# A change to a kernel

A Trainium2 kernel in Tile for eight cores. Each change is traced through the code before it is run; then its result is given, and at the end why.

## The inputs

From the reference program:

~~~python
kernel_name = 'mk_early_fusion_d1_tok_img512_r4_ea23ac'
~~~

The reference program's inputs, by name, type and shape, before any split over the cores:

~~~text
x: bfloat16 [32, 3, 224, 224]
txt: bfloat16 [32, 77, 128]
L0_tok_w: bfloat16 [128, 768]
L0_tok_b: bfloat16 [128]
L0_attn_w_qkv: bfloat16 [384, 128]
L0_attn_b_qkv: bfloat16 [384]
L0_attn_w_pre: bfloat16 [8, 8]
L0_attn_w_post: bfloat16 [8, 8]
L0_attn_w_out: bfloat16 [128, 128]
L0_attn_b_out: bfloat16 [128]
L0_ffn_Wg: bfloat16 [128, 8]
L0_ffn_W1: bfloat16 [8, 128, 512]
L0_ffn_b1: bfloat16 [8, 512]
L0_ffn_W2: bfloat16 [8, 512, 128]
L0_ffn_b2: bfloat16 [8, 128]
L0_ffn_ln_g: bfloat16 [128]
L0_ffn_ln_b: bfloat16 [128]
L0_ffn_out_g: bfloat16 [128]
L0_ffn_out_b: bfloat16 [128]
~~~

## The kernel

This version passes the check below.

~~~python
from contextlib import ExitStack
import ml_dtypes
import numpy as np
import concourse.bass as bass
from concourse import mybir
from concourse.libnrt import (
    PhysicalAddress,
    get_dma_mask_from_physical,
    logical_to_physical_core_id,
)
F32 = mybir.dt.float32
BF16 = mybir.dt.bfloat16
ALU = mybir.AluOpType
ACTF = mybir.ActivationFunctionType
PSUM = bass.MemoryType.PSUM
NB = 4
T = 273
TP = 276
NTOK = NB * T
IC = 91
NH = 8
JL = 17
EPS = 1e-5
SHIFT = 40.0
ZLO = 1e-25
CH = [(c * 128, min(128, NTOK - c * 128)) for c in range(9)]
GROUPS = [(0, 4), (4, 9)]
SENDS = [(0, 4), (4, 7), (7, 9)]
PREPS = [(0, 2), (2, 4), (4, 6), (6, 9)]
C_I, C_R, C_G, C_M = 0, 128, 256, 384
C_N = 388
def input_shard_spec():
    core = ("core_a", "core_b", "hbm")
    return {"x": (core, None, None, None), "txt": (core, None, None)}
def _rope_tables():
    inv = (1.0 / 10000.0 ** (np.arange(0, 16, 4, dtype=np.float32) / np.float32(16))).astype(np.float32)
    n = np.arange(T)
    loc = (n % 64).astype(np.float32)
    chk = (n // 64).astype(np.float32)
    tab = np.zeros((128, 2, T), np.float32)
    for p in range(128):
        dd = p % 16
        ang = (loc if dd < 8 else chk) * inv[dd % 4]
        tab[p, 0] = np.cos(ang)
        tab[p, 1] = np.sin(ang)
    return tab
def _consts():
    m = np.zeros((128, C_N), np.float32)
    m[np.arange(128), C_I + np.arange(128)] = 1.0
    for p in range(128):
        if p % 8 < 4:
            m[p + 4, C_R + p] = -1.0
        else:
            m[p - 4, C_R + p] = 1.0
        m[p // 16, C_G + p] = 1.0
        m[p, C_M + p // 32] = 1.0
    return m.astype(ml_dtypes.bfloat16)
def kernel(tc, ins, outs):
    nc = tc.nc
    ins = {k: v[tuple(slice(None) for _ in v.shape)] for k, v in ins.items()}
    out = outs[0][:, :, :]
    V, A, P, PE, SP = nc.vector, nc.scalar, nc.gpsimd, nc.tensor, nc.sync
    rope_d = nc.inline_tensor(_rope_tables(), name="rope_tab")
    cst_d = nc.inline_tensor(_consts(), name="const_tab")
    es = ExitStack()
    with es:
        const = es.enter_context(tc.tile_pool(name="const", bufs=1))
        big = es.enter_context(tc.tile_pool(name="big", bufs=1))
        work = es.enter_context(tc.tile_pool(name="work", bufs=2))
        ppool = es.enter_context(tc.tile_pool(name="ppool", bufs=10))
        small = es.enter_context(tc.tile_pool(name="small", bufs=4))
        dram = es.enter_context(tc.tile_pool(name="dram", bufs=1, space=bass.MemoryType.DRAM))
        psU = es.enter_context(tc.tile_pool(name="psU", bufs=2, space=PSUM))
        ps1 = ExitStack()
        psL = ps1.enter_context(tc.tile_pool(name="psL", bufs=3, space=PSUM))
        psM = ps1.enter_context(tc.tile_pool(name="psM", bufs=3, space=PSUM))
        cst = const.tile([128, C_N], BF16, name="cst")
        tokw_n = const.tile([128, 768], BF16, name="tokw_n")
        xs = [big.tile([96, 14, 224], BF16, name=f"xs{b}") for b in range(NB)]
        def load_x(b, engs):
            src = ins["x"][b].rearrange("c (hp py) w -> c py hp w", py=16)
            for c in range(3):
                engs[c].dma_start(out=xs[b][c * 16 : (c + 1) * 16], in_=src[c])
                engs[c].dma_start(out=xs[b][48 + c * 16 : 64 + c * 16, :, 0:223], in_=src[c][:, :, 1:224])
        SP.dma_start(out=cst[:], in_=cst_d[:, :])
        A.dma_start(out=tokw_n[:], in_=ins["L0_tok_w"])
        load_x(0, (SP, A, SP))
        vecs = const.tile([8, 128], BF16, name="vecs")
        A.dma_start(out=vecs[0:1], in_=ins["L0_tok_b"].unsqueeze(0))
        A.dma_start(out=vecs[1:4], in_=ins["L0_attn_b_qkv"].rearrange("(s c) -> s c", s=3))
        txt16 = const.tile([98, NB, 128], BF16, name="txt16")
        P.memset(txt16[:], 0.0)
        P.dma_start(out=txt16[0:77], in_=ins["txt"].rearrange("b t d -> t b d"))
        wqkv_n = const.tile([128, 3, 128], BF16, name="wqkv_n")
        SP.dma_start(out=wqkv_n[:], in_=ins["L0_attn_w_qkv"].rearrange("(s c) d -> c s d", s=3))
        rope = const.tile([128, 2, T], F32, name="rope")
        SP.dma_start(out=rope[:], in_=rope_d[:, :, :])
        wpp = const.tile([8, 2, 8], BF16, name="wpp")
        P.dma_start(out=wpp[:, 0], in_=ins["L0_attn_w_pre"])
        P.dma_start(out=wpp[:, 1], in_=ins["L0_attn_w_post"])
        wpost_bc = const.tile([128, 8, 8], BF16, name="wpost_bc")
        P.dma_start(out=wpost_bc[:], in_=ins["L0_attn_w_post"].flatten().partition_broadcast(128).rearrange("p (g h) -> p g h", g=8))
        P.dma_start(out=vecs[4:5], in_=ins["L0_ffn_ln_g"].unsqueeze(0))
        P.dma_start(out=vecs[5:6], in_=ins["L0_ffn_ln_b"].unsqueeze(0))
        load_x(1, (SP, A, SP))
        load_x(2, (P, A, P))
        load_x(3, (P, SP, P))
        wout_n = const.tile([128, 128], BF16, name="wout_n")
        SP.dma_start(out=wout_n[:], in_=ins["L0_attn_w_out"])
        rows_bc = const.tile([128, 3, 128], BF16, name="rows_bc")
        bout1 = const.tile([1, 128], BF16, name="bout1")
        SP.dma_start(out=bout1[:], in_=ins["L0_attn_b_out"].unsqueeze(0))
        ones1 = const.tile([1, 128], BF16, name="ones1")
        P.memset(ones1[:], 1.0)
        SP.dma_start(out=rows_bc[:, 1], in_=ins["L0_ffn_out_g"].partition_broadcast(128))
        SP.dma_start(out=rows_bc[:, 2], in_=ins["L0_ffn_out_b"].partition_broadcast(128))
        wg16 = const.tile([128, 8], BF16, name="wg16")
        SP.dma_start(out=wg16[:], in_=ins["L0_ffn_Wg"])
        b1_n = const.tile([8, 512], BF16, name="b1_n")
        SP.dma_start(out=b1_n[:], in_=ins["L0_ffn_b1"])
        b2_n = const.tile([8, 128], BF16, name="b2_n")
        SP.dma_start(out=b2_n[:], in_=ins["L0_ffn_b2"])
        W1 = big.tile([128, 8, 512], BF16, name="W1")
        W2 = big.tile([128, 8, 4, 128], BF16, name="W2")
        for q in range(2):
            SP.dma_start(out=W1[:, 4 * q : 4 * q + 4], in_=ins["L0_ffn_W1"][4 * q : 4 * q + 4].rearrange("e d h -> d e h"))
            SP.dma_start(out=W2[:, 4 * q : 4 * q + 4], in_=ins["L0_ffn_W2"][4 * q : 4 * q + 4].rearrange("e (p c) d -> p e c d", c=4))
        ident = cst[:, C_I : C_I + 128]
        identf = const.tile([128, 128], F32, name="identf")
        V.tensor_copy(identf[:], ident)
        nhalf = const.tile([128, 8], F32, name="nhalf")
        V.memset(nhalf[:], -0.5)
        neg_shift = const.tile([128, 1], F32, name="neg_shift")
        V.memset(neg_shift[:], -SHIFT)
        KL = [big.tile([128, 2, 4, 32], BF16, name=f"KL{i}") for i in range(NB)]
        v1_all = big.tile([128, NB, 2, 129], BF16, name="v1_all")
        vl_all = big.tile([128, NB, 4, 129], BF16, name="vl_all")
        v1s = [v1_all[:, i] for i in range(NB)]
        vls = [vl_all[:, i] for i in range(NB)]
        xls = [big.tile([128, 4, 32], BF16, name=f"xls{i}") for i in range(NB)]
        kg_all = big.tile([128, NB * 8, TP], BF16, name="kg_all")
        qr_all = big.tile([128, NB, TP], BF16, name="qr_all")
        kgs = [kg_all[:, 8 * i : 8 * i + 8] for i in range(NB)]
        qrs = [qr_all[:, i] for i in range(NB)]
        rz_all = big.tile([IC, NB, 3, 8], F32, name="rz_all")
        for i in range(NB):
            V.memset(KL[i][:], 0.0)
            V.memset(xls[i][:], 0.0)
            V.memset(v1s[i][:, :, 128:129], 1.0)
            V.memset(vls[i][:], 0.0)
            V.tensor_copy(vls[i][:, :, 128:129], cst[:, C_M : C_M + 4].unsqueeze(2))
        iota8 = const.tile([128, 8], F32, name="iota8")
        P.iota(iota8[:], pattern=[[1, 8]], base=0, channel_multiplier=0, allow_small_or_imprecise_dtypes=True)
        h = big.tile([98, NB, 3, 128], F32, name="h")
        for b in range(NB):
            (A.copy if b == 0 else P.tensor_copy)(h[:, b, 2], txt16[:, b])
        tokw = const.tile([96, 8, 128], BF16, name="tokw")
        tokw_r = const.tile([128, 8, 2, 48], BF16, name="tokw_r")
        tw = tokw_n[:].rearrange("e (k q x) -> e q x k", q=8, x=2)
        V.tensor_copy(tokw_r[:, 0:4], tw[:, 0:4])
        V.tensor_copy(tokw_r[:, 4:8], tw[:, 4:8])
        tw = tokw_r[:].rearrange("e q x k -> e q (x k)")
        for q in range(2):
            ps = psL.tile([96, 4, 128], F32, name="ps_tokw", tag="L")
            for i in range(4):
                PE.matmul(ps[:, i], lhsT=tw[:, q * 4 + i], rhs=ident, start=True, stop=True)
            V.tensor_copy(tokw[:, q * 4 : q * 4 + 4], ps[:])
        ps = psU.tile([128, 512], F32, name="ps_vec", tag="U")
        PE.matmul(ps[:, 0:4], lhsT=vecs[0:4], rhs=ident[0:4, 0:4], start=True, stop=True)
        vcol = const.tile([128, 4], F32, name="vcol")
        V.tensor_copy(vcol[:], ps[:, 0:4])
        def weight_prep():
            vcol16 = const.tile([128, 4], BF16, name="vcol16")
            V.tensor_copy(vcol16[:], vcol[:])
            wT = const.tile([128, 5, 128], BF16, name="wT")
            ps = psL.tile([128, 512], F32, name="ps_w", tag="L")
            for s in range(2):
                PE.matmul(ps[:, s * 256 : s * 256 + 256], lhsT=wqkv_n[:, s], rhs=cst[:, 0:256], start=True, stop=True)
            A.copy(wT[:, 0:4], ps[:].rearrange("p (s c) -> p s c", s=4))
            ps = psL.tile([128, 512], F32, name="ps_w2", tag="L")
            PE.matmul(ps[:, 0:128], lhsT=wqkv_n[:, 2], rhs=ident, start=True, stop=True)
            A.copy(wT[:, 4], ps[:, 0:128])
            wexp = const.tile([8, 8, 16], BF16, name="wexp")
            P.tensor_copy(wexp[:], wpp[:, 0].unsqueeze(2).to_broadcast([8, 8, 16]))
            ps = psU.tile([128, 512], F32, name="ps_wp", tag="U")
            PE.matmul(ps[:, 0:2], lhsT=cst[:, C_R : C_R + 128], rhs=vcol16[:, 1:3], start=True, stop=True)
            PE.matmul(ps[:, 8:16], lhsT=wexp[:].rearrange("g h d -> g (h d)"), rhs=ident[0:8, 0:8], start=True, stop=True)
            PE.matmul(ps[:, 16:24], lhsT=cst[0:8, C_G : C_G + 128], rhs=wpp[:, 1], start=True, stop=True)
            brot = const.tile([128, 2], F32, name="brot")
            V.tensor_copy(brot[:], ps[:, 0:2])
            wpg = const.tile([128, 8], F32, name="wpg")
            V.tensor_scalar(wpg[:], ps[:, 8:16], 0.25, None, op0=ALU.mult)
            wpt = const.tile([128, 8], F32, name="wpt")
            spost = const.tile([128, 1], F32, name="spost")
            V.tensor_scalar(wpt[:], ps[:, 16:24], 1.0, 0.0, op0=ALU.mult, op1=ALU.add, accum_out=spost[:])
            aob = const.tile([128, 1], F32, name="aob")
            V.tensor_tensor(aob[:], spost[:], vcol[:, 3:4], op=ALU.mult)
            return wT, brot, wpg, aob
        h_d = dram.tile([NTOK, 128], F32, name="h_d")
        h_r = big.tile([128, 9, 128], F32, name="h_r")
        aoT = big.tile([128, NTOK], BF16, name="aoT")
        def prep(b):
            pe_ps = psM.tile([128, 14, 14], F32, name="pe_ps", tag="m")
            xv = xs[b][:].rearrange("k hp (wp px) -> k hp wp px", px=16)
            for q in range(8):
                PE.matmul(pe_ps[:], lhsT=tokw[:, q], rhs=xv[:, :, :, 2 * q], start=(q == 0), stop=(q == 7))
            hT = work.tile([128, 196], F32, name="hT")
            A.activation(hT[:], pe_ps[:].rearrange("p a b -> p (a b)"), ACTF.Identity, bias=vcol[:, 0:1])
            st = small.tile([98, 3, 6], F32, name="st")
            mv = small.tile([98, 3, 2], F32, name="mv")
            V.bn_stats(st[:, 2], h[:, b, 2])
            yield
            V.bn_aggr(mv[:, 2], st[:, 2])
            yield
            ht_ps = psM.tile([98, 2, 128], F32, name="ht_ps", tag="m")
            for c in range(2):
                mark[b] = PE.transpose(ht_ps[:, c], hT[:, c * 98 : c * 98 + 98], identf[:])
            (V.tensor_copy if b == 0 else A.copy)(h[:, b, 0:2], ht_ps[:])
            yield
            yield
            V.bn_stats(st[:, 0], h[:, b, 0])
            yield
            V.bn_stats(st[:, 1], h[:, b, 1])
            yield
            for c in range(2):
                V.bn_aggr(mv[:, c], st[:, c])
            yield
            ve = small.tile([98, 3, 1], F32, name="ve")
            V.tensor_scalar(ve[:], mv[:, :, 1:2], EPS, None, op0=ALU.add)
            rs = small.tile([98, 3, 1], F32, name="rs")
            P.tensor_tensor(rs[:], ve[:], nhalf[0:98, 0:3].unsqueeze(2), op=ALU.pow)
            rows = h_d[b * T : b * T + 196].rearrange("(c p) d -> p c d", c=2)
            SP.dma_start(out=rows, in_=h[:, b, 0:2])
            SP.dma_start(out=h_d[b * T + 196 : (b + 1) * T], in_=h[0:77, b, 2])
            yield
            yield
            yield
            xn = work.tile([98, 3, 128], BF16, name="xn")
            nb = small.tile([98, 3, 1], F32, name="nb")
            V.scalar_tensor_tensor(nb[:], mv[:, :, 0:1], -1.0, rs[:], op0=ALU.mult, op1=ALU.mult)
            yield
            for c in range(3):
                if b == 0 and c < 2:
                    V.tensor_scalar(xn[:, c], h[:, b, c], rs[:, c], nb[:, c], op0=ALU.mult, op1=ALU.add)
                else:
                    A.activation(xn[:, c], h[:, b, c], ACTF.Identity, bias=nb[:, c], scale=rs[:, c])
            yield
            yield
            xT_ps = psM.tile([128, 294], BF16, name="xT_ps", tag="m")
            for c in range(3):
                PE.transpose(xT_ps[:, c * 98 : c * 98 + 98], xn[:, c], ident[0:98, 0:98])
            xT = work.tile([128, 294], BF16, name="xT")
            A.copy(xT[:, 0:T], xT_ps[:, 0:T])
            P.tensor_copy(xls[b][:, :, 0:JL], xT[:, 256:T].unsqueeze(1).to_broadcast([128, 4, JL]))
            yield "half"
            qp = {}
            t = {}
            def mm(s, r):
                qp[s, r] = psM.tile([128, T], F32, name="q_ps", tag="m")
                mark[f"q{b}"] = PE.matmul(qp[s, r][:], lhsT=wT[:, 2 * s + r], rhs=xT[:, 0:T], start=True, stop=True)
            def rot(s, r):
                tt = work.tile([128, T], F32, name=f"t{s}{r}")
                bias = vcol[:, 1 + s : 2 + s] if r == 0 else brot[:, s : s + 1]
                V.scalar_tensor_tensor(tt[:], qp[s, r][:], bias, rope[:, r], op0=ALU.add, op1=ALU.mult)
                t[s, r] = tt
            mm(1, 0)
            mm(1, 1)
            yield
            rot(1, 0)
            yield
            rot(1, 1)
            mm(0, 0)
            yield
            kr = work.tile([128, T], F32, name="kr")
            ksum = small.tile([128, 1], F32, name="ksum")
            V.scalar_tensor_tensor(kr[:], t[1, 0][:], 1.0, t[1, 1][:], op0=ALU.mult, op1=ALU.add, accum_out=ksum[:])
            mm(0, 1)
            yield
            rot(0, 0)
            yield
            kmean = small.tile([128, 1], F32, name="kmean")
            V.tensor_scalar(kmean[:], ksum[:], -1.0 / T, None, op0=ALU.mult)
            kg = kgs[b]
            dve_g = (0, 1, 4, 5) if b == 0 else ()
            def kgen(half, eng):
                for g in range(4 * half, 4 * half + 4):
                    if (eng is V) == (g in dve_g):
                        eng.tensor_scalar(kg[:, g, 0:T], kr[:], kmean[:], wpg[:, g : g + 1], op0=ALU.add, op1=ALU.mult)
                if eng is P:
                    mark[f"kl{b}"] = P.tensor_copy(KL[b][:, half, :, 0:JL], kg[:, 4 * half : 4 * half + 4, 256:T])
            rot(0, 1)
            v_ps = psM.tile([128, 3, 128], F32, name="v_ps", tag="m")
            for c in range(2):
                PE.matmul(v_ps[:, c], lhsT=xT[:, c * 128 : c * 128 + 128], rhs=wT[:, 4], start=True, stop=True)
            PE.matmul(v_ps[:, 2], lhsT=xls[b][:].rearrange("p h j -> p (h j)"), rhs=wT[:, 4], start=True, stop=True)
            if b == 0:
                kgen(0, V)
            kgen(0, P)
            yield
            qr = qrs[b]
            (V if b == 0 else P).tensor_tensor(qr[:, 0:T], t[0, 0][:], t[0, 1][:], op=ALU.add)
            if b == 0:
                kgen(1, V)
            kgen(1, P)
            A.copy(v1s[b][:, :, 0:128], v_ps[:, 0:2])
            for q in range(4):
                qs = slice(32 * q, 32 * q + 32)
                A.copy(vls[b][qs, q, 0:128], v_ps[qs, 2])
            yield "end"
        TILES = [(0, 0), (0, 1), (1, 0), (1, 1), (2, 0), (2, 1), (-1, 0), (3, 0), (3, 1), (-1, 1), (4, 0), (4, 1), (5, 0), (5, 1), (6, 0), (6, 1), (7, 0), (7, 1)]
        UG = [(0, 3), (3, 6), (6, 8)]
        class Attention:
            def __init__(self, b):
                self.b = b
                self.un = work.tile([IC, 3, 8, 128], BF16, name="un")
                self.pt = work.tile([128, 18 * T], BF16, name="pt")
                self.pmap = {t: self.pt[:, i * T : i * T + T] for i, t in enumerate(TILES)}
            def A(self, k):
                b = self.b
                qr, kg = qrs[b], kgs[b]
                kl = KL[b][:].rearrange("p a h j -> p a (h j)")
                c0, c1 = 512 * k, min(512 * k + 512, 18 * T)
                L = psL.tile([128, 512], F32, name="L")
                for ti in range(c0 // T, (c1 - 1) // T + 1):
                    g, half = TILES[ti]
                    lh = kl[:, half] if g < 0 else kg[:, g, half * 128 : half * 128 + 128]
                    a, z = max(c0, ti * T), min(c1, ti * T + T)
                    PE.matmul(L[:, a - c0 : z - c0], lhsT=lh, rhs=qr[:, a - ti * T : z - ti * T], start=True, stop=True)
                A.activation(self.pt[:, c0:c1], L[:, 0 : c1 - c0], ACTF.Exp, bias=neg_shift[:])
            def U(self, gi, ic, fill=lambda: None):
                b, un, pmap = self.b, self.un, self.pmap
                v1, vl = v1s[b], vls[b]
                h0, h1 = UG[gi]
                n = h1 - h0
                isl = slice(ic * IC, ic * IC + IC)
                U = psU.tile([IC, 3, 129], F32, name="U")
                for k in range(n):
                    hh = h0 + k
                    for c in range(2):
                        PE.matmul(U[:, k], lhsT=pmap[hh, c][:, isl], rhs=v1[:, c], start=(c == 0), stop=False)
                    PE.matmul(U[:, k], lhsT=pmap[-1, hh // 4][:, isl], rhs=vl[:, hh % 4], start=False, stop=True)
                rz = rz_all[:, b, ic, h0:h1]
                V.reciprocal(rz.unsqueeze(2), U[:, 0:n, 128:129])
                fill()
                rw = small.tile([IC, 3, 8], F32, name="rw")
                wp = wpost_bc[0:IC, :, h0:h1].rearrange("p g h -> p h g")
                V.tensor_tensor(rw[:, 0:n], wp, rz.unsqueeze(2).to_broadcast([IC, n, 8]), op=ALU.mult)
                fill()
                V.tensor_tensor(
                    un[:, ic, h0:h1].rearrange("p h (g d) -> p h g d", d=16),
                    U[:, 0:n, 0:128].rearrange("p h (g d) -> p h g d", d=16),
                    rw[:, 0:n].unsqueeze(3).to_broadcast([IC, n, 8, 16]),
                    op=ALU.mult,
                )
            def ao(self):
                b, un = self.b, self.un
                ao_ps = psM.tile([128, T], F32, name="ao_ps", tag="m")
                for ic in range(3):
                    for g in range(NH):
                        PE.matmul(ao_ps[:, ic * IC : ic * IC + IC], lhsT=un[:, ic, g], rhs=ident[0:IC, 0:IC], start=(g == 0), stop=(g == NH - 1))
                A.activation(aoT[:, b * T : (b + 1) * T], ao_ps[:], ACTF.Identity, bias=aob[:])
        def unsafe_flag():
            rzf = rz_all[:].rearrange("p b c h -> p (b c h)")
            ok1 = const.tile([IC, NB * 24], F32, name="ok1")
            V.tensor_scalar(ok1[:], rzf, ZLO, None, op0=ALU.is_ge)
            ok2 = const.tile([IC, NB * 24], F32, name="ok2")
            cnt = const.tile([IC, 1], F32, name="cnt")
            V.scalar_tensor_tensor(ok2[:], rzf, 1e25, ok1[:], op0=ALU.is_le, op1=ALU.mult, accum_out=cnt[:])
            one = const.tile([IC, 1], F32, name="one")
            P.memset(one[:], 1.0)
            f_ps = psM.tile([1, 1], F32, name="f_ps", tag="m")
            PE.matmul(f_ps[:], lhsT=cnt[:], rhs=one[:], start=True, stop=True)
            flag = const.tile([1, 1], mybir.dt.int32, name="flag")
            V.tensor_scalar(flag[:], f_ps[:], IC * NB * 24 - 0.5, None, op0=ALU.is_lt)
            return nc.values_load(flag[:], min_val=0, max_val=1)
        def exact_attention():
            ac = work.tile([IC, 3, 128], F32, name="xa")
            with tc.For_i(0, NB, 1) as b:
                P.memset(ac[:], 0.0)
                with tc.For_i(0, NH, 1) as g:
                    for ic in range(3):
                        L = psL.tile([IC, T], F32, name="xL", tag="L")
                        PE.matmul(
                            L[:],
                            lhsT=qr_all[:, bass.ds(b, 1), ic * IC : ic * IC + IC].rearrange("p o t -> p (o t)"),
                            rhs=kg_all[:, bass.ds(b * 8 + g, 1), 0:T].rearrange("p o t -> p (o t)"),
                            start=True,
                            stop=True,
                        )
                        mx = small.tile([IC, 1], F32, name="xmx")
                        V.reduce_max(mx[:], L[:], axis=mybir.AxisListType.X)
                        V.tensor_scalar(mx[:], mx[:], -1.0, None, op0=ALU.mult)
                        p = work.tile([IC, T], BF16, name="xp")
                        z = small.tile([IC, 1], F32, name="xz")
                        A.activation(p[:], L[:], ACTF.Exp, bias=mx[:], accum_out=z[:])
                        V.reciprocal(z[:], z[:])
                        rw = small.tile([IC, 8], F32, name="xrw")
                        V.tensor_scalar(rw[:], wpost_bc[0:IC, :, bass.ds(g, 1)].rearrange("p a o -> p (a o)"), z[:], None, op0=ALU.mult)
                        tp = psM.tile([128, 3, 92], BF16, name="xtp", tag="m")
                        for c in range(3):
                            w = min(128, T - c * 128)
                            PE.transpose(tp[0:w, c, 0:IC], p[:, c * 128 : c * 128 + w], ident[0:IC, 0:IC])
                        pT = work.tile([128, 3, 92], BF16, name="xpT")
                        A.copy(pT[:, 0:2, 0:IC], tp[:, 0:2, 0:IC])
                        A.copy(pT[0:JL, 2, 0:IC], tp[0:JL, 2, 0:IC])
                        U = psU.tile([IC, 128], F32, name="xU", tag="U")
                        for c in range(2):
                            PE.matmul(U[:], lhsT=pT[:, c, 0:IC], rhs=v1_all[:, bass.ds(b, 1), c, 0:128].rearrange("p o t -> p (o t)"), start=(c == 0), stop=False)
                        PE.matmul(U[:], lhsT=pT[0:JL, 2, 0:IC], rhs=vl_all[0:JL, bass.ds(b, 1), 0, 0:128].rearrange("p o t -> p (o t)"), start=False, stop=True)
                        un = work.tile([IC, 128], F32, name="xun")
                        V.tensor_tensor(
                            un[:].rearrange("p (g d) -> p g d", d=16),
                            U[:].rearrange("p (g d) -> p g d", d=16),
                            rw[:].unsqueeze(2).to_broadcast([IC, 8, 16]),
                            op=ALU.mult,
                        )
                        P.tensor_tensor(ac[:, ic], ac[:, ic], un[:], op=ALU.add)
                ao_ps = psM.tile([128, T], F32, name="ao_ps", tag="m")
                for ic in range(3):
                    PE.transpose(ao_ps[:, ic * IC : ic * IC + IC], ac[:, ic], identf[0:IC, 0:IC])
                A.activation(aoT[:, bass.ds(b * T, T)], ao_ps[:], ACTF.Identity, bias=aob[:])
        xnT = big.tile([128, NTOK], BF16, name="xnT")
        h2 = big.tile([128, 9, 128], F32, name="h2")
        acc = big.tile([128, 9, 128], F32, name="acc")
        conf = big.tile([128, 9, 8], F32, name="conf")
        outsb = [big.tile([128, g1 - g0, 128], BF16, name=f"outsb{i}") for i, (g0, g1) in enumerate(SENDS)]
        recv = [dram.tile([8, CH[g1 - 1][0] + CH[g1 - 1][1] - CH[g0][0], 128], BF16, name=f"recv{i}") for i, (g0, g1) in enumerate(SENDS)]
        W1c = W1[:].rearrange("d e (p c) -> d e c p", c=4)
        og_b = rows_bc[:, 1]
        ob_b = rows_bc[:, 2]
        def ffn_weights():
            woT = const.tile([128, 128], BF16, name="woT")
            ps = psM.tile([128, 512], F32, name="ps_wo", tag="m")
            PE.matmul(ps[:, 0:128], lhsT=wout_n[:], rhs=ident, start=True, stop=True)
            A.copy(woT[:], ps[:, 0:128])
            b1c = const.tile([128, 4, 8], F32, name="b1c")
            gb = const.tile([128, 2], F32, name="gb")
            ps = psM.tile([128, 512], F32, name="ps_b1", tag="m")
            for c in range(4):
                PE.matmul(ps[:, c * 8 : c * 8 + 8], lhsT=b1_n[:].rearrange("e (p c) -> e c p", c=4)[:, c], rhs=ident[0:8, 0:8], start=True, stop=True)
            PE.matmul(ps[:, 32:34], lhsT=vecs[0:6], rhs=ident[0:6, 4:6], start=True, stop=True)
            A.copy(b1c[:], ps[:, 0:32].rearrange("p (c e) -> p c e", c=4))
            A.copy(gb[:], ps[:, 32:34])
            wgf = const.tile([128, 8], F32, name="wgf")
            with tc.issue_after(mark["kl2"].ins):
                P.tensor_copy(wgf[:], wg16[:])
            return woT, b1c, gb, wgf
        def ffn_prep(a, z):
            n = z - a
            rows = [(ci, CH[ci][0], CH[ci][1]) for ci in range(a, z)]
            pr0 = 128
            full = [r for r in rows if r[2] == 128]
            SP.dma_start(out=h_r[:, a : a + len(full)], in_=h_d[a * 128 : (a + len(full)) * 128].rearrange("(c p) d -> p c d", p=128))
            if len(full) < n:
                P.memset(h_r[:, z - 1], 0.0)
                SP.dma_start(out=h_r[0 : rows[-1][2], z - 1], in_=h_d[rows[-1][1] : NTOK])
            yield
            y_ps = psM.tile([128, n, 128], F32, name="y_ps", tag="m")
            for k, (ci, c0, pr) in enumerate(rows):
                PE.matmul(y_ps[0:pr, k], lhsT=aoT[:, c0 : c0 + pr], rhs=woT[:], start=True, stop=False)
                PE.matmul(y_ps[0:pr, k], lhsT=ones1[:, 0:pr], rhs=bout1[:], start=False, stop=True)
            yield
            yield
            if len(full) == n:
                V.tensor_tensor(h2[:, a:z], y_ps[:], h_r[:, a:z], op=ALU.add)
            else:
                V.tensor_tensor(h2[:, a : z - 1], y_ps[:, 0 : n - 1], h_r[:, a : z - 1], op=ALU.add)
                pr = rows[-1][2]
                P.tensor_copy(h2[:, z - 1], h_r[:, z - 1])
                V.tensor_tensor(h2[0:pr, z - 1], y_ps[0:pr, n - 1], h_r[0:pr, z - 1], op=ALU.add)
            yield
            st = small.tile([128, 4, 6], F32, name="st2")
            mv = small.tile([128, 4, 2], F32, name="mv2")
            for k in range(n + 1):
                if k < n:
                    V.bn_stats(st[:, k], h2[:, a + k])
                if k:
                    V.bn_aggr(mv[:, k - 1], st[:, k - 1])
                yield
            aw = small.tile([128, 2, 4], F32, name="aw")
            V.tensor_scalar(aw[:, 0, 0:n], mv[:, 0:n, 1], EPS, None, op0=ALU.add)
            yield
            rc = small.tile([128, 4], F32, name="rc")
            V.reciprocal(rc[:, 0:n], aw[:, 0, 0:n])
            yield
            V.tensor_tensor(rc[:, 0:n], rc[:, 0:n], mv[:, 0:n, 1], op=ALU.mult)
            yield
            V.tensor_scalar(aw[:, 1, 0:n], rc[:, 0:n], EPS, None, op0=ALU.add)
            rp = small.tile([128, 3, 4], F32, name="rp")
            P.tensor_tensor(rp[:, 0:2, 0:n], aw[:, :, 0:n], nhalf[:, 0 : 2 * n].rearrange("p (a n) -> p a n", a=2), op=ALU.pow)
            yield
            yield
            yield
            yield
            V.tensor_tensor(rp[:, 2, 0:n], rp[:, 0, 0:n], rp[:, 1, 0:n], op=ALU.mult)
            nm = small.tile([128, 2, 4], F32, name="nm")
            V.scalar_tensor_tensor(nm[:, 0, 0:n], mv[:, 0:n, 0], -1.0, rp[:, 0, 0:n], op0=ALU.mult, op1=ALU.mult)
            yield
            V.scalar_tensor_tensor(nm[:, 1, 0:n], mv[:, 0:n, 0], -1.0, rp[:, 2, 0:n], op0=ALU.mult, op1=ALU.mult)
            yield
            xl = work.tile([128, 4, 128], F32, name="xl")
            xc = work.tile([128, 4, 128], F32, name="xc")
            for k in range(n):
                V.tensor_scalar(xc[:, k], h2[:, a + k], rp[:, 2, k : k + 1], nm[:, 1, k : k + 1], op0=ALU.mult, op1=ALU.add)
                P.tensor_scalar(xl[:, k], h2[:, a + k], rp[:, 0, k : k + 1], nm[:, 0, k : k + 1], op0=ALU.mult, op1=ALU.add)
                yield
            xc_ps = psM.tile([128, 4, 128], F32, name="xc_ps", tag="m")
            for k in range(n):
                PE.transpose(xc_ps[:, k], xc[:, k], identf[:])
            yield
            yield
            xf = work.tile([128, 4, 128], F32, name="xf")
            V.tensor_scalar(xf[:, 0:n], xc_ps[:, 0:n], gb[:, 0:1], gb[:, 1:2], op0=ALU.mult, op1=ALU.add)
            c0, c1 = rows[0][1], rows[-1][1] + rows[-1][2]
            P.tensor_copy(xnT[:, c0:c1], xf[:].rearrange("p k t -> p (k t)")[:, 0 : c1 - c0])
            yield
            lg_ps = psM.tile([128, 4, 8], F32, name="lg_ps", tag="m")
            for k in range(n):
                PE.matmul(lg_ps[:, k], lhsT=xf[:, k], rhs=wgf[:], start=True, stop=True)
                if k % 2:
                    yield
            yield
            yield
            lg = small.tile([128, 4, 8], F32, name="lg")
            V.tensor_copy(lg[:, 0:n], lg_ps[:, 0:n])
            yield
            m8 = small.tile([128, 4, 8], F32, name="m8")
            ix = small.tile([128, 4, 8], mybir.dt.uint32, name="ix")
            for k in range(n):
                V.max(m8[:, k], lg[:, k])
            df = small.tile([128, 4, 1], F32, name="df")
            V.tensor_tensor(df[:, 0:n], m8[:, 0:n, 0:1], m8[:, 0:n, 1:2], op=ALU.subtract)
            th = small.tile([128, 4, 1], F32, name="th")
            A.activation(th[:, 0:n], df[:, 0:n], ACTF.Tanh, scale=0.5)
            cc = small.tile([128, 2, 4, 1], F32, name="cc")
            P.tensor_scalar(cc[:, 0, 0:n], th[:, 0:n], 0.5, 0.5, op0=ALU.mult, op1=ALU.add)
            P.tensor_scalar(cc[:, 1, 0:n], th[:, 0:n], -0.5, 0.5, op0=ALU.mult, op1=ALU.add)
            yield
            for k in range(n):
                V.max_index(ix[:, k], m8[:, k], lg[:, k])
            yield
            ixf = small.tile([128, 4, 2], F32, name="ixf")
            V.tensor_copy(ixf[:, 0:n], ix[:, 0:n, 0:2])
            yield
            oh = small.tile([128, 2, 4, 8], F32, name="oh")
            io = iota8[:].unsqueeze(1).to_broadcast([128, n, 8])
            for k in range(2):
                V.tensor_tensor(oh[:, k, 0:n], io, ixf[:, 0:n, k : k + 1].to_broadcast([128, n, 8]), op=ALU.is_equal)
            yield
            for k in range(2):
                V.tensor_tensor(oh[:, k, 0:n], oh[:, k, 0:n], cc[:, k, 0:n].to_broadcast([128, n, 8]), op=ALU.mult)
            yield
            V.tensor_tensor(conf[:, a:z], oh[:, 0, 0:n], oh[:, 1, 0:n], op=ALU.add)
            yield
            cT_ps = psM.tile([8, 4, 128], F32, name="cT_ps", tag="m")
            for k in range(n):
                PE.transpose(cT_ps[:, k], conf[:, a + k], identf[:])
            cT = work.tile([8, 4, 128], BF16, name="cT")
            A.copy(cT[:, 0:n], cT_ps[:, 0:n])
            yield
            yield
            a_ps = psM.tile([128, 4, 128], F32, name="a_ps", tag="m")
            for k in range(n):
                PE.matmul(a_ps[:, k], lhsT=cT[:, k], rhs=b2_n[:], start=True, stop=True)
            yield
            yield
            V.tensor_tensor(acc[:, a:z], a_ps[:, 0:n], xl[:, 0:n], op=ALU.add)
            P.tensor_tensor(h2[:, a:z], h2[:, a:z], ob_b.unsqueeze(1).to_broadcast([128, n, 128]), op=ALU.add)
            yield "end"
        def final(gi):
            a, z = SENDS[gi]
            n = z - a
            st = small.tile([128, 4, 6], F32, name="st3")
            mv = small.tile([128, 4, 2], F32, name="mv3")
            for k in range(n):
                V.bn_stats(st[:, k], acc[:, a + k])
                if k:
                    V.bn_aggr(mv[:, k - 1], st[:, k - 1])
                yield
            V.bn_aggr(mv[:, n - 1], st[:, n - 1])
            yield
            ve = small.tile([128, 4], F32, name="ve3")
            V.tensor_scalar(ve[:, 0:n], mv[:, 0:n, 1], EPS, None, op0=ALU.add)
            rs = small.tile([128, 4], F32, name="rs3")
            P.tensor_tensor(rs[:, 0:n], ve[:, 0:n], nhalf[:, 0:n], op=ALU.pow)
            yield
            zt = work.tile([128, 4, 128], F32, name="zt")
            for k in range(n):
                V.scalar_tensor_tensor(zt[:, k], acc[:, a + k], mv[:, k, 0:1], og_b, op0=ALU.subtract, op1=ALU.mult)
                yield
            for k in range(n):
                V.scalar_tensor_tensor(outsb[gi][:, k], zt[:, k], rs[:, k : k + 1], h2[:, a + k], op0=ALU.mult, op1=ALU.add)
                yield
        def ychunks(pend):
            hid, t0, e = pend[0][0:3]
            cis = [r[3] for r in pend]
            Y = psU.tile([128, 2, 128], F32, name="Y", tag="U")
            for k, ci in enumerate(cis):
                c0, pr = CH[ci]
                for c in range(4):
                    PE.matmul(Y[0:pr, k], lhsT=hid[:, c, c0 - t0 : c0 - t0 + pr], rhs=W2[:, e, c], start=(c == 0), stop=(c == 3))
            for k, ci in enumerate(cis):
                pr = CH[ci][1]
                V.scalar_tensor_tensor(acc[0:pr, ci], Y[0:pr, k], conf[0:pr, ci, e : e + 1], acc[0:pr, ci], op0=ALU.mult, op1=ALU.add)
            del pend[:]
        def pop2(pend):
            two = [pend.pop(0) for _ in range(min(2, len(pend)))]
            if two:
                ychunks(two)
        def experts(units, fill, psH, hw, pend, rate, hook=None):
            done = 0
            for e, g0, g1 in units:
                t0, t1 = CH[g0][0], CH[g1 - 1][0] + CH[g1 - 1][1]
                nt = t1 - t0
                pieces = [(0, nt)] if nt <= 512 else [(0, nt // 2), (nt // 2, nt // 2)]
                np_, w0 = len(pieces), pieces[0][1]
                hid = work.tile([128, 4, 580], BF16, name="hid", bufs=3)
                for c in range(4):
                    H = psH.tile([128, hw], F32, name="L")
                    for pi, (o, w) in enumerate(pieces):
                        PE.matmul(H[:, pi * 512 : pi * 512 + w], lhsT=W1c[:, e, c], rhs=xnT[:, t0 + o : t0 + o + w], start=True, stop=True)
                    A.activation(
                        hid[:, c, 0:nt].rearrange("p (a w) -> p a w", a=np_),
                        H[:, 0 : np_ * 512].rearrange("p (a w) -> p a w", a=np_)[:, :, 0:w0],
                        ACTF.Gelu_apprx_tanh,
                        bias=b1c[:, c, e : e + 1],
                    )
                    if c > 0:
                        pop2(pend)
                    if hook:
                        hook(done, c, fill)
                    done += c == 3
                    for _ in range(rate):
                        if fill:
                            g = fill.pop(0)
                            if next(g, "end") != "end":
                                fill.append(g)
                pend += [(hid, t0, e, ci) for ci in range(g0, g1)]
            return hid, pend
        def exact_experts(hid7):
            a, z = GROUPS[0]
            with tc.For_i(0, 7, 1) as e:
                hid = work.tile([128, 4, 512], BF16, name="xhid", bufs=1)
                for c in range(4):
                    H = psL.tile([128, 512], F32, name="L")
                    PE.matmul(H[:], lhsT=W1[:, bass.ds(e, 1)].rearrange("d o (p c) -> d (o c) p", c=4)[:, c], rhs=xnT[:, 0:512], start=True, stop=True)
                    A.activation(hid[:, c], H[:], ACTF.Gelu_apprx_tanh, bias=b1c[:, c, bass.ds(e, 1)])
                for ci in range(a, z):
                    Y = psU.tile([128, 4, 128], F32, name="Y", tag="U")
                    for c in range(4):
                        PE.matmul(Y[:, 0], lhsT=hid[:, c, ci * 128 : ci * 128 + 128], rhs=W2[:, bass.ds(e, 1), c].rearrange("p o d -> p (o d)"), start=(c == 0), stop=(c == 3))
                    V.scalar_tensor_tensor(acc[:, ci], Y[:, 0], conf[:, ci, bass.ds(e, 1)], acc[:, ci], op0=ALU.mult, op1=ALU.add)
            for c in range(4):
                H = psL.tile([128, 512], F32, name="L")
                PE.matmul(H[:], lhsT=W1c[:, 7, c], rhs=xnT[:, 0:512], start=True, stop=True)
                A.activation(hid7[:, c, 0:512], H[:], ACTF.Gelu_apprx_tanh, bias=b1c[:, c, 7:8])
        def step(gens, k=1):
            for _ in range(k):
                while gens:
                    r = next(gens[0], "end")
                    if r is not None:
                        gens.pop(0)
                    if r != "end":
                        break
        def until(g, mark):
            while next(g) != mark:
                pass
        mark = {}
        preps = [prep(b) for b in range(NB)]
        next(preps[0])
        wT, brot, wpg, aob = weight_prep()
        until(preps[0], "half")
        until(preps[0], "end")
        with tc.issue_after(mark["q0"].ins):
            next(preps[1])
        next(preps[1])
        att = [Attention(0)]
        att[0].A(0)
        next(preps[1])
        next(preps[1])
        att[0].A(1)
        for _ in range(4):
            next(preps[1])
        att[0].A(2)
        until(preps[1], "half")
        att[0].A(3)
        fq = []
        for b in range(NB):
            if b + 1 < NB:
                fq.append(preps[b + 1])
            if b + 2 < NB:
                fq.append(preps[b + 2])
            if b == 2:
                woT, b1c, gb, wgf = ffn_weights()
                fq += [ffn_prep(0, 4)]
            fill = lambda: step(fq)
            a = att[b]
            def U(g, ic):
                a.U(g, ic, fill)
            def An(k):
                if b + 1 < NB:
                    if k == 0:
                        att.append(Attention(b + 1))
                    att[b + 1].A(k)
            fill()
            a.A(4)
            U(0, 0)
            a.A(5)
            U(0, 1)
            a.A(6)
            if b:
                att[b - 1].ao()
            fill()
            U(0, 2)
            a.A(7)
            fill()
            U(1, 0)
            a.A(8)
            fill()
            U(1, 1)
            a.A(9)
            fill()
            U(1, 2)
            An(0)
            fill()
            U(2, 0)
            An(1)
            U(2, 1)
            An(2)
            fill()
            U(2, 2)
            if b < 2:
                while fq:
                    step(fq)
            An(3)
        att[3].ao()
        while fq:
            step(fq)
        bad = unsafe_flag()
        fq = [ffn_prep(4, 6), ffn_prep(6, 9)]
        hid7, pend = experts([(e, *GROUPS[0]) for e in range(8)], fq, psL, 512, [], 4)
        while fq:
            step(fq)
        with tc.If(bad > 0):
            exact_attention()
            for a, z in ((0, 3), (3, 6), (6, 9)):
                for _ in ffn_prep(a, z):
                    pass
            exact_experts(hid7)
        ps1.close()
        psL2 = es.enter_context(tc.tile_pool(name="psL2", bufs=3, space=PSUM))
        fin = [final(i) for i in range(3)]
        units = [(e, 4, 9) for e in range(6)] + [(e, 4, 7) for e in (6, 7)] + [(e, 7, 9) for e in (6, 7)]
        def hook(u, c, fill):
            if u == 1 and c == 0:
                fill.append(fin[0])
            if u == 8 and c == 2:
                fill.append(fin[1])
        _, pend = experts(units, [], psL2, 1024, pend, 3, hook)
        for _ in range(3):
            next(fin[1], None)
        pop2(pend)
        for k in range(20):
            next(fin[1], None)
            next(fin[2], None)
        outf = out.flatten().rearrange("(r t d) -> r t d", r=8, d=128)
        with tc.collective(
            replica_groups=[list(range(8))],
            shared_outs=[r[:] for r in recv],
            sems=len(SENDS),
        ) as cc:
            for gi, (g0, g1) in enumerate(SENDS):
                t0, t1 = CH[g0][0], CH[g1 - 1][0] + CH[g1 - 1][1]
                nf = sum(1 for ci in range(g0, g1) if CH[ci][1] == 128)
                for arm in tc.SwitchCoreId([mybir.EngineType.Pool, mybir.EngineType.SP], n=256):
                    rank = arm.logical % 8
                    node = arm.node_id_4
                    def phys(r, arm=arm, rank=rank, node=node):
                        return logical_to_physical_core_id(arm.logical - rank + r, node)
                    def send(dst_ap, src_ap, arm=arm, node=node, phys=phys, gi=gi):
                        dst = PhysicalAddress.from_phys(phys(0), node_id=node)
                        cc.remote_dma(
                            dst_ap,
                            src_ap,
                            remote_sem=cc.sems[gi],
                            pid=dst.pnc,
                            routing_id=dst.rid,
                            dma_engine_mask=get_dma_mask_from_physical(arm.pa.phys, phys(0)),
                        )
                    if rank != 0:
                        send(recv[gi][rank, 0 : nf * 128].rearrange("(c p) d -> p c d", p=128), outsb[gi][:, 0:nf])
                        if nf < g1 - g0:
                            send(recv[gi][rank, nf * 128 : t1 - t0], outsb[gi][0 : t1 - t0 - nf * 128, nf])
                    else:
                        if gi == 0:
                            cc.wait_entry_barrier(synchronizes=[r[:] for r in recv])
                        nsend = 1 if nf == g1 - g0 else 2
                        inc = nsend * sum(bin(get_dma_mask_from_physical(phys(r), phys(0))).count("1") for r in range(1, 8))
                        SP.dma_start(out=outf[0, t0 : t0 + nf * 128].rearrange("(c p) d -> p c d", p=128), in_=outsb[gi][:, 0:nf])
                        if nf < g1 - g0:
                            SP.dma_start(out=outf[0, t0 + nf * 128 : t1], in_=outsb[gi][0 : t1 - t0 - nf * 128, nf])
                        cc.wait_inc(cc.sems[gi], inc, acquire=[recv[gi][:]])
                        SP.dma_start(out=outf[1:8, t0:t1], in_=recv[gi][1:8])
~~~

## The check

Each version is built for the chip and then run in the instruction-level simulator with its race detector on. The run must end, and the outputs must be finite and agree with the reference within bounds. A version can fail by a data race, a semaphore race, a deadlock, NaN or inf, wrong values, a read of memory that it has not written, or a refusal by the build. The simulator fills memory that was never written with NaN and refuses most reads of bytes that still belong to an earlier tile. Tile gives a tile its slot at its first write; tiles of one tag take their slots in the order in which the code first writes them, while other ready work may be reordered; a deadlock over slots is found when the kernel is built. The race detector takes semaphore waits and drains, with what follows from them, as order. Queue order serves between TensorE's matmuls and transposes, except in the row-tile case below; on another engine it does not order a compute instruction's write after an earlier compute instruction's read, whatever the distance. It also counts as data races, when nothing orders them, two engines on one PSUM bank and 32-partition quadrant, reads included; two matmuls from different row tiles of one tiling mode into one bank and quadrant; and two Pool instructions in which different Q7 cores both read or both write the same 16 partitions, the cores being counted from each operand's start partition. A wait on an engine's compute instruction covers its earlier compute instructions. Most reads of SBUF or PSUM bytes last written under another tensor's name are refused, padding included.

## Change 1, to the kernel above

~~~diff
--- before.py
+++ after.py
@@ -578,11 +578,8 @@
                     V.bn_aggr(mv[:, k - 1], st[:, k - 1])
                 yield
             V.bn_aggr(mv[:, n - 1], st[:, n - 1])
-            yield
-            ve = small.tile([128, 4], F32, name="ve3")
-            V.tensor_scalar(ve[:, 0:n], mv[:, 0:n, 1], EPS, None, op0=ALU.add)
             rs = small.tile([128, 4], F32, name="rs3")
-            P.tensor_tensor(rs[:, 0:n], ve[:, 0:n], nhalf[:, 0:n], op=ALU.pow)
+            P.tensor_scalar(rs[:, 0:n], mv[:, 0:n, 1], EPS, -0.5, op0=ALU.add, op1=ALU.pow)
             yield
             zt = work.tile([128, 4, 128], F32, name="zt")
             for k in range(n):
@@ -625,10 +622,10 @@
                         ACTF.Gelu_apprx_tanh,
                         bias=b1c[:, c, e : e + 1],
                     )
-                    if c > 0:
-                        pop2(pend)
                     if hook:
                         hook(done, c, fill)
+                    elif c > 0:
+                        pop2(pend)
                     done += c == 3
                     for _ in range(rate):
                         if fill:
@@ -750,19 +747,28 @@
         ps1.close()
         psL2 = es.enter_context(tc.tile_pool(name="psL2", bufs=3, space=PSUM))
         fin = [final(i) for i in range(3)]
-        units = [(e, 4, 9) for e in range(6)] + [(e, 4, 7) for e in (6, 7)] + [(e, 7, 9) for e in (6, 7)]
+        units = [(e, 4, 9) for e in range(7)] + [(7, 4, 7), (7, 7, 9)]
+        def adv(g, k):
+            for _ in range(k):
+                next(g, None)
         def hook(u, c, fill):
             if u == 1 and c == 0:
                 fill.append(fin[0])
-            if u == 8 and c == 2:
-                fill.append(fin[1])
-        _, pend = experts(units, [], psL2, 1024, pend, 3, hook)
-        for _ in range(3):
-            next(fin[1], None)
+            if u == 8:
+                if c == 0:
+                    pop2(pend)
+                    adv(fin[1], 2)
+                if c == 1:
+                    pop2(pend)
+                    adv(fin[1], 2)
+            elif c > 0:
+                pop2(pend)
+        experts(units, [], psL2, 1024, pend, 3, hook)
+        adv(fin[1], 3)
         pop2(pend)
-        for k in range(20):
-            next(fin[1], None)
-            next(fin[2], None)
+        adv(fin[2], 3)
+        adv(fin[1], 10)
+        adv(fin[2], 10)
         outf = out.flatten().rearrange("(r t d) -> r t d", r=8, d=128)
         with tc.collective(
             replica_groups=[list(range(8))],
~~~

### Trace

1. The diff, in order.
 - `final`: the V add into `ve3`, one yield and the Pool `tensor_tensor` pow go. One `P.tensor_scalar(rs[:, 0:n], mv[:, 0:n, 1], EPS, -0.5, op0=ALU.add, op1=ALU.pow)` replaces them. Tag `ve3` disappears.
 - `experts`: `pop2(pend)` moves behind `if hook: ... elif c > 0`, so a caller with a hook must pop by itself.
 - Units: experts 0 to 6 over chunks 4..8, then (7,4,7) and (7,7,9). That is 9 units instead of 10.
 - `adv` is a new helper. `hook` now pops and advances `fin[1]`. The tail is reordered. Tags touched are `hid`, `Y`/U, `L` in psL2, and `acc`, `st3`, `mv3`, `rs3`, `zt`, `outsb`.

2. The Pool instruction. The input `mv[:, 0:n, 1]` is [128, n], fp32, step 2. The output `rs[:, 0:n]` is [128, n] fp32. Both lie in SBUF, so the rule that GpSimd cannot touch PSUM is met. Pool already runs `pow` through `tensor_tensor` and two-op `tensor_scalar` in `P.tensor_scalar(cc[:, 0, 0:n], th[:, 0:n], 0.5, 0.5, ...)`. The combination of `pow` with an immediate is new. The Trainium skill does not list which ALU ops Pool's `tensor_scalar` takes. The printed lines show the op and the instruction form separately on this engine, and nothing in them conflicts.

3. Is the value the same? Old: (var + EPS) ^ -0.5 with `nhalf` = -0.5. New: op0 adds EPS, op1 raises to -0.5, in that order. Variance is not negative, so the base is at least about 1e-5. Chunk 8's rows 68..127 count too: `acc[:, a:z]` is written on all 128 partitions by `V.tensor_tensor(acc[:, a:z], a_ps[:, 0:n], xl[:, 0:n], op=ALU.add)`. Hence `mv` is written there and finite.

4. Who orders Pool's read of `mv` after V's last `bn_aggr`? The removed V add used to sit between them. Tile tracks the access V write → Pool read on tile `mv3` and inserts the semaphore. The later `scalar_tensor_tensor` reads `rs` on V, again a tracked dependency. All operands start at partition 0, so each Q7 core works on its own 16 partitions.

5. First call of `experts`: `hook=None`, so `elif c > 0: pop2(pend)` runs as before. Each unit adds 4 entries. The next unit takes 2 at c=1, 2 at c=2 and none at c=3. After expert 7, 4 entries remain, with `hid7` and chunks 0..3.

6. Does the hook pop the same list? `pend` in the kernel is bound by `hid7, pend = experts(...)`, which returns the list object it was passed. In the second call `pend += [...]` extends that object in place, and `pop2` uses `pop(0)`. The caller no longer rebinds `pend`, so the closure and the parameter stay one list.

7. Second call, first trips. Unit 0 (expert 0): c=0 no pop; c=1 chunks 0,1; c=2 chunks 2,3; c=3 empty, where `if two:` guards. It then adds 5 entries. Unit 1: c=0 appends `fin[0]`, whose `acc[0..3]` are already complete in program order. The three steps after it in c=0 run bn_stats on chunks 0, 1 and 2. c=1,2,3 pop 2, 2, 1. The third pop takes one entry, because the next unit's entries are not yet added, so no pop mixes two `hid` tiles.

8. Does `fin[0]` finish? It has 4 + 1 + 4 + 4 = 13 yields, at three steps per c. It is done in unit 2, and the final "end" removes it from `fill`.

9. Last trips. Unit 6 adds chunks 4..8 for expert 6. Unit 7 (7,4,7) pops them 2, 2, 1 at c=1..3, then adds 4,5,6. Unit 8 (7,7,9): c=0 pops 4,5 and advances `fin[1]` by 2, which is bn_stats of 4, then bn_stats of 5 with bn_aggr of the first. c=1 pops 6 and advances 2: bn_stats of 6 with bn_aggr 1, then the last bn_aggr with `rs`. So is any `acc` chunk read before its last expert? `acc[6]` gets expert 7 at c=1, just ahead of its bn_stats. None is early. c=2,3 enter the `u == 8` branch and do nothing; there is nothing left to pop.

10. Tail. Unit 8's entries 7,8 are added after c=3. `adv(fin[1], 3)` runs the three `zt` lines. `pop2` takes chunks 7,8. `adv(fin[2], 3)`: bn_stats 7; bn_stats 8 with bn_aggr; last bn_aggr with `rs`. `adv(fin[1], 10)` writes three `outsb` chunks and ends. `adv(fin[2], 10)` has two `zt`, two outputs, then the end. All of `outsb[0..2]` is written before the collective reads it.

11. Expert coverage: chunks 4..8 get experts 0..6 from seven full units. Expert 7 comes from units 7 (4..6) and 8 (7,8). Each pair occurs once, in ascending expert order as before.

12. Shapes. Full: nt = 580, pieces 290 + 290 at columns 0 and 512, each in its own bank. (7,4,7): 896 - 512 = 384, one piece. (7,7,9): 1092 - 896 = 196, one piece; chunk 8's columns are 128..195, with pr = 68. All fit `hid` at 580 and H at 1024 fp32. PSUM: psL2 3 × 2 banks plus psU 2 gives 8 of 8, unchanged.

13. Slots. `hid` has bufs=3. At unit 8 its new tile needs the slot of unit 5, whose last Y was emitted in unit 6. `zt` has 2 slots: `fin[2]`'s takes `fin[0]`'s, long finished. `st3`, `mv3`, `rs3` each see three tiles in four slots. Y alternates two banks, and the third waits on V's `scalar_tensor_tensor` for the first, which depends on nothing later. No cycle forms.

14. Semaphores: the sends, `inc`, and the entry barrier are untouched. SENDS still matches chunks (4,7) and (7,9).

15. Weighing: scheduling counts close everywhere. The riskiest new item is the immediate `pow` on Pool in `P.tensor_scalar`; its nearest support is the existing Pool `pow` and the two-op Pool `tensor_scalar`. The riskiest new read is `fin[1]`'s bn_stats of `acc[6]`, closed by `pop2(pend)` before `adv(fin[1], 2)` at c=1. The forecast is a pass, with a build refusal as the remaining doubt.

Verdict before the run: it passes the check (chance of passing: 88 in 100).

### Result

The version was refused by the build.

~~~text
AssertionError: tensor_scalar on nc.gpsimd: op0=add and op1=pow must each be one of bypass, add, subtract, mult, max, min, is_equal, is_gt, is_ge, is_le, is_lt, the Pool engine's TENSOR_SCALAR op set (neuron-cc: NCC_IXCG966 "Instruction engine check failed (Pool)"; a bit-vector op pair is a Vector-engine-only form there, NCC_IBIR766). not_equal and the bit-vector ops run on nc.vector.tensor_scalar; divide, pow, mod and abs_max on neither engine's tensor_scalar
~~~

## Trying a fix

The message names `op0=add` and `op1=pow` on `nc.gpsimd` and lists the ops Pool's `tensor_scalar` takes. `add` is listed; `pow` is not, and the message puts it on neither engine's `tensor_scalar`. The change set this off in `final`, with `P.tensor_scalar(rs[:, 0:n], mv[:, 0:n, 1], EPS, -0.5, op0=ALU.add, op1=ALU.pow)`. Step 2 inferred the form from two separate instructions. The other Pool `tensor_scalar` lines use only `mult` and `add`, and every other `pow` is a `P.tensor_tensor` with `nhalf`. A repair that keeps `pow` must supply var + EPS as a tile and raise it through that form. Moving the line to V would be refused too. Keeping both halves on Pool still removes the Vector add and the yield, so the counts given to `adv` stay valid.

~~~diff
--- before.py
+++ after.py
@@ -580,5 +580,7 @@
             V.bn_aggr(mv[:, n - 1], st[:, n - 1])
             rs = small.tile([128, 4], F32, name="rs3")
-            P.tensor_scalar(rs[:, 0:n], mv[:, 0:n, 1], EPS, -0.5, op0=ALU.add, op1=ALU.pow)
+            ve = small.tile([128, 4], F32, name="ve3")
+            P.tensor_scalar(ve[:, 0:n], mv[:, 0:n, 1], 1.0, EPS, op0=ALU.mult, op1=ALU.add)
+            P.tensor_tensor(rs[:, 0:n], ve[:, 0:n], nhalf[:, 0:n], op=ALU.pow)
             yield
             zt = work.tile([128, 4, 128], F32, name="zt")
~~~

Both Pool instructions use ops and forms that the passing kernel already builds, and multiplying by 1.0 leaves the variance exact. `ve3` returns with three tiles in four slots, as before the change. Every operand starts at partition 0, so no two Q7 cores share partitions, and Tile tracks `ve`. The remaining risk is a fault in the new unit list or tail that the refusal hid; the recount of pops and steps finds none. Chance of passing: 93 in 100.

The patched version passed the check.

The run confirms that the refusal is gone and that no second fault shows behind it, with the new unit list and the reordered tail in place; the patched version was not run on a chip. The patch cures the fault, for the check: `pow` is now issued in a form that the build accepts. It adds no order beyond the data dependency through `ve`. It gives up the single instruction, since Pool now runs two.

## Why change 1 failed

The op set comes from the build's own message and belongs to the instruction form, not to the engine alone: what Pool may do in `tensor_tensor` does not extend to its `tensor_scalar`. Before the change, `final` kept the add of EPS apart and took the exponent from the tile `nhalf`, so no such pair arose. `final` is a generator, so the refusal comes when `fin[0]` is advanced past its last `bn_aggr`, ahead of the reordered tail.

On a chip. The build refuses this version, so no program exists and nothing reaches a chip.

The trace in hindsight. Step 2 went wrong. It noted that `pow` with an immediate in `P.tensor_scalar` was new, and then let support for the op and support for the form, found on different instructions, stand for the combination. Step 15 named this item as the riskiest and still counted it as supported.

The printed kernel held a hint. Every `pow` in it takes its exponent from `nhalf`, a constant tile set by `V.memset(nhalf[:], -0.5)`, with a separate V add of EPS in front. A tile of constants and an extra instruction are what one builds when an immediate exponent is not available. That is evidence and no proof; the message gives the op set itself.

Step 8's count of 13 yields holds, as do the pop counts in steps 7 and 9; the patched version keeps those lines and passes.

To carry over. When a change adds a Pool `tensor_scalar` or alters its ops, check both `op0` and `op1` against the set the Pool `tensor_scalar` accepts. That Pool takes `pow` in `tensor_tensor` does not carry over, and `pow` is refused in the Vector engine's `tensor_scalar` too; a constant exponent tile in the passing code is a sign of it.
